# A change to a kernel

A Trainium2 kernel in raw Bass. Each change is traced through the code before it is run; then its result is given, and at the end why.

## The inputs

From the reference program:

~~~python
kernel_name = 'mk_adj_resnorm_d2_adj_r2_372e08'
_drawn_inputs = setup_inputs
def setup_inputs(seed: int=0):
    np.random.seed(seed)
    _w = jnp.asarray
    def _rec_inputs():
        import jax
        import jax.numpy as jnp
        _gk = jax.random.key(seed)
        x = -0.0004776 + 1.001 * jax.random.normal(jax.random.fold_in(_gk, 1), (1354, 512), jnp.float32)
        _a = jax.random.bernoulli(jax.random.fold_in(_gk, 2), 0.0118168, (1354, 1354))
        _a = jnp.logical_or(_a, jnp.eye(1354, dtype=bool))
        _af = _a.astype(jnp.float32)
        adj = _af
        return (x, adj)
    x, adj = _rec_inputs()
    def _L0_gnn_setup():
        import jax, jax.numpy as jnp
        import numpy as np
        N, H, E, HEADS = (1500, 512, 10000, 8)
        DK = H // HEADS
        key = jax.random.key(seed)
        k1, k2, k3, k4 = jax.random.split(key, 4)
        inst_feature = jax.random.normal(k1, (N, H), dtype=jnp.float32)
        rel_pair_index = jax.random.randint(k2, (E, 2), 0, N, dtype=jnp.int64)
        agg = jnp.zeros((N, N), dtype=jnp.float32)
        agg = agg.at[rel_pair_index[:, 0], rel_pair_index[:, 1]].set(1.0)
        agg = agg.at[jnp.arange(N), jnp.arange(N)].set(1.0)
        std = float(np.sqrt(2.0 / (H + DK)))
        Wq = jax.random.normal(k3, (H, H), dtype=jnp.float32) * std
        Wk = jax.random.normal(k4, (H, H), dtype=jnp.float32) * std
        bq = jnp.zeros((H,), dtype=jnp.float32)
        bk = jnp.zeros((H,), dtype=jnp.float32)
        return {'inst_feature': inst_feature, 'aggregator_matrix': agg, 'rel_pair_index': rel_pair_index, 'Wq': Wq, 'bq': bq, 'Wk': Wk, 'bk': bk}
    _L0_gnn_all = _L0_gnn_setup()
    _L0_gnn_in = {k: v for k, v in _L0_gnn_all.items() if k in ('rel_pair_index', 'Wq', 'bq', 'Wk', 'bk')}
    del _L0_gnn_all
    def _L1_gnn_setup():
        import jax, jax.numpy as jnp
        import numpy as np
        N = 4096
        D = 512
        def adjacent_mat(adj):
            adj = adj + jnp.eye(adj.shape[0], dtype=adj.dtype)
            deg = jnp.sum(adj, axis=1)
            dinv = jnp.where(deg > 0, deg ** (-0.5), 0.0).astype(adj.dtype)
            return dinv[:, None] * adj * dinv[None, :]
        key = jax.random.key(seed)
        k1, k2 = jax.random.split(key)
        x = jax.random.normal(k1, (N, D), dtype=jnp.float32)
        Coefficient2 = 1e-08 * jnp.ones((N, N), dtype=jnp.float32)
        A = jax.random.uniform(k2, (N, N), dtype=jnp.float32)
        return {'x': x, 'Coefficient2': Coefficient2, 'A': A}
    _L1_gnn_all = _L1_gnn_setup()
    _L1_gnn_in = {k: v for k, v in _L1_gnn_all.items() if k in ()}
    del _L1_gnn_all
    return {'x': x, 'adj': adj, 'L0_gnn_rel_pair_index': _L0_gnn_in['rel_pair_index'], 'L0_gnn_Wq': _L0_gnn_in['Wq'], 'L0_gnn_bq': _L0_gnn_in['bq'], 'L0_gnn_Wk': _L0_gnn_in['Wk'], 'L0_gnn_bk': _L0_gnn_in['bk']}
def setup_inputs(seed=0):
    import zlib
    import numpy as np
    out = dict(_drawn_inputs(seed))
    spreads = {'L0_gnn_bq': (0.0, 0.8), 'L0_gnn_bk': (0.0, 0.8)}
    factors = {'L0_gnn_Wq': 4.81, 'L0_gnn_Wk': 4.595}
    for name, (base, spread) in spreads.items():
        noise = np.random.default_rng([zlib.crc32(name.encode()), seed]).standard_normal(out[name].shape)
        drawn = base * np.exp(spread * noise) if base else spread * noise
        out[name] = jnp.asarray(drawn.astype(out[name].dtype))
    for name, factor in factors.items():
        out[name] = (out[name] * factor).astype(out[name].dtype)
    return out
~~~

## The kernel

This version passes the check below. Parts that the changes do not touch are left out, as marked.

~~~python
import concourse.bass as bass
from concourse import mybir
from concourse.alu_op_type import AluOpType as ALU
from contextlib import ExitStack
import numpy as np
ACT = mybir.ActivationFunctionType
AX = mybir.AxisListType
f32, bf16, f16, i32 = mybir.dt.float32, mybir.dt.bfloat16, mybir.dt.float16, mybir.dt.int32
P = 128
N, H = 1354, 512
HEADS = 8
DK = H // HEADS
E = 10000
C = -(-N // P)
NP = C * P
TAIL = N - (C - 1) * P
EC = -(-E // P)
EFULL = E // EC
EREST = E - EFULL * EC
HC = H // P
# ... lines 21 to 23 left out
E_ZERO = float(np.exp(-DIAG))
FAR = 1e30
XS, ZS = 2048.0, 64.0
EXPONENT = 0x7F800000
# ... lines 28 to 35 stand in the diff
EX_S, EX_0, EX_D, EX_ONE, EX_FIRST, EX_N = 0, HEADS, 2 * HEADS, 3 * HEADS, 3 * HEADS + 1, 3 * HEADS + 2
class Steps:
    def __init__(self, eng, sem, base=0, by=1):
        self.eng, self.sem, self.base, self.by, self.n = eng, sem, base, by, 0
    def __call__(self, instruction):
# ... lines 41 to 47 stand in the diff
        ctx.enter_context(nc.allow_non_contiguous_dma(reason="the adjacency's diagonal"))
        def sb(name, shape, dt):
            return ctx.enter_context(nc.sbuf_tensor(name, shape, dt))
        def sem(name):
            return ctx.enter_context(nc.semaphore(name))
        at = sb("at", [P, C, NP], f16)
        bm = sb("bm", [P, C, NP], f16)
        xs = sb("xs", [P, C, H], f32)
# ... lines 56 to 58 left out
        gath = sb("gath", [P, 2, H], f32)
        gath_u = sb("gath_u", [P, HU], f32)
        gath_t = sb("gath_t", [P, 2, HC, P], f32)
        biases = sb("biases", [1, 2, H], f32)
        slot_cols = sb("slot_cols", [P, P, ECP], f16)
        xt = work[:, 0:2 * C * H].rearrange("p (s c d) -> p s c d", s=2, c=C)
        onehot = work[:, 0:ECP * P].rearrange("p (s c) -> p s c", c=ECP)
        words = work[:, :].bitcast(f32)
        rows_e = words[:, ECP * P // 2:ECP * P // 2 + NP]
        diag = words[:, 0:10 * P].rearrange("p (h s) -> p h s", h=10)
        far = words[:, 10 * P:18 * P].rearrange("p (h s) -> p h s", h=HEADS)
        prod = words[:, 18 * P:18 * P + H]
        k_sb = words[:, 18 * P + H:18 * P + 2 * H]
        zt = u[:, :, :].rearrange("p c d -> p (c d)")[:, 0:C * H].bitcast(f16).rearrange("p (s c d) -> p s c d", s=2, c=C)
        stg = stage[:, :].rearrange("p (s n) -> p s n", s=STAGES)
        w_sb = stage[:, 0:2 * HC * H].rearrange("p (w c n) -> p w c n", w=2, c=HC)
        ident = sb("ident", [P, P], f32)
        ident16 = sb("ident16", [P, P], f16)
# ... lines 77 to 89 left out
        code = sb("code", [P, EC, 3], f16)
# ... lines 91 to 97 left out
        slots = sb("slots", [P, EC, 5], f32)
        scores = sb("scores", [P, EC, HEADS], f32)
        exps = sb("exps", [P, EC, EX_N], f32)
        so = sb("so", [P, 5], f32)
        so_i = sb("so_i", [P, 2], i32)
        other = sb("other", [P, 2], f32)
        ahead = sb("ahead", [P, 1], f32)
        earlier = sb("earlier", [P, 4], f32)
# ... lines 106 to 109 left out
        s8 = sb("s8", [P, HEADS], f32)
# ... lines 111 to 120 left out
        coef = sb("coef", [P, 4], f32)
        one_z = sb("one_z", [P, C], f32)
        one_c = sb("one_c", [P, C], f32)
        one_x = sb("one_x", [P, C], f32)
        a_ii = sb("a_ii", [P, C], f32)
        row3 = sb("row3", [P, C, 3], f32)
        row_a = sb("row_a", [P, C], f32)
        deg = sb("deg", [P, C], f32)
# ... lines 129 to 147 stand in the diff
        stage_in = [sem(f"stage_in{i}") for i in range(STAGES)]
        at_even = sem("at_even")
# ... lines 150 to 155 left out
        peak_found = sem("peak_found")
# ... lines 157 to 160 left out
        x_hi = sem("x_hi")
        x_lo = sem("x_lo")
# ... lines 163 to 169 stand in the diff
        v_step = sem("v_step")
        v_passed = sem("v_passed")
# ... lines 172 to 175 left out
        u_stored = sem("u_stored")
# ... lines 177 to 185 stand in the diff
        l1_turned_sb = sem("l1_turned_sb")
# ... lines 187 to 189 left out
        l1_tile = sem("l1_tile")
# ... lines 191 to 196 left out
        l2_arg = sem("l2_arg")
# ... lines 198 to 204 stand in the diff
        l3_sum = sem("l3_sum")
# ... lines 206 to 217 stand in the diff
        bx_done = sem("bx_done")
# ... lines 219 to 224 stand in the diff
        std1 = sem("std1")
        scaled = sem("scaled")
        out_done = sem("out_done")
        x_rows = x[0:(C - 1) * P, :].rearrange("(c p) d -> p c d", p=P)
# ... lines 229 to 234 left out
        def _(sp):
            sp.wait_ge(pads, 1)
            sp.dma_start(raw[0:EFULL, :, :], pairs[0:EFULL * EC, :].rearrange("(p c) two -> p c two", c=EC)).then_inc(pairs_in, 16)
# ... lines 238 to 245 stand in the diff
                    sp.wait_ge(at_odd if j % 2 else at_even, j // 2 + 1)
                rows = P if k < C - 1 else TAIL
                sp.dma_start(stg[0:rows, k % STAGES, 0:N], adj_t[k * P:k * P + rows, :]).then_inc(stage_in[k % STAGES], 16)
            sp.dma_start(a_ii[:, 0:C - 1].rearrange("p (c o) -> p c o", o=1), bass.AP(tensor=adj_t.tensor, offset=0, ap=[[N + 1, P], [P * (N + 1), C - 1], [1, 1]])).then_inc(aii_in, 16)
            sp.dma_start(a_ii[0:TAIL, C - 1:C],
                         bass.AP(tensor=adj_t.tensor, offset=(C - 1) * P * (N + 1), ap=[[N + 1, TAIL], [1, 1]])).then_inc(aii_in, 16)
            sp.dma_start(biases[0:1, 0, :], bq.rearrange("(o n) -> o n", o=1)).then_inc(bias_in, 16)
            sp.dma_start(biases[0:1, 1, :], bk.rearrange("(o n) -> o n", o=1)).then_inc(bias_in, 16)
            sp.wait_ge(at_even, (C + 1) // 2)
# ... lines 255 to 268 left out
        def _(pool):
# ... lines 270 to 282 left out
            pool.iota(slot_id[:, :], pattern=[[P, EC]], base=0, channel_multiplier=1, **imp).then_inc(consts, 1)
# ... lines 284 to 286 left out
            for c in range(EC):
                pool.indirect_dma_start(out=kept[:, c:c + 1], out_offset=None, in_=adj_flat,
                                        in_offset=bass.IndirectOffsetOnAxis(ap=at_idx[:, c:c + 1], axis=0)).then_inc(kept_in, 16)
            def pool_wait(signal, value):
# ... lines 291 to 313 stand in the diff
            act.wait_ge(scale_ready, 1)
            for k in range(C):
                act.activation(xt[:, 0, k, :], xs[:, k, :], ACT.Copy, scale=scale[:, 0:1]).then_inc(x_hi, 1)
                if k % 2 == 0:
# ... lines 318 to 321 left out
                    act.activation(at[0:rows, k, 0:N], stg[0:rows, k % STAGES, 0:N], ACT.Copy).then_inc(at_even, 1)
            def ax_evacuate(i, bank):
                act.wait_ge(ax_done, i + 1)
                act.activation(u[:, i, 0:H], ps[:, bank, :], ACT.Copy, scale=scale[:, 1:2]).then_inc(ax_out, 1)
            def adj_rows(r):
                for n, (lo, hi) in enumerate(PIECES):
# ... lines 328 to 346 stand in the diff
                    act.wait_ge(l1_turned, 2 * t + w + 1)
                    act.activation(gath_t[:, 1 - w, :, :], ps[:, 4 - w, :].rearrange("p (c s) -> p c s", c=HC),
                                   ACT.Copy).then_inc(l1_turned_sb, 1)
                act.wait_ge(l1_k, t + 1)
                act.activation(k_sb, ps[:, 6, :], ACT.Copy).then_inc(l1_k_sb, 1)
# ... lines 352 to 364 stand in the diff
                               scale=dinv_z[:, i:i + 1]).then_inc(zt_hi, 1)
            for i in range(C):
                act.wait_ge(var1, i + 1)
                act.activation(std[:, i:i + 1], mv[:, i, 1:2], ACT.Sqrt, bias=eps_c[:, 0:1]).then_inc(std1, 1)
        @block.tensor
        def _(pe):
            def together(bank_free, ready, matrix, terms, done):
                def k_step(k, first, last):
                    ready(k)
                    for i in GROUP_A:
                        if first:
                            bank_free(i)
                        for s in range(2):
                            m = pe.matmul(ps[:, i, :], matrix[:, k, i * P:(i + 1) * P], terms[:, s, k, :],
                                          start=first and s == 0, stop=last and s == 1)
                        if last:
                            m.then_inc(done, 1)
                k_step(0, True, False)
# ... lines 383 to 399 stand in the diff
            pe.wait_ge(pads, 7)
            pe.wait_ge(scale_found, 1)
            pe.matmul(ps[:, 7, P:P + 2], ones[0:1, :], peak_i[0:1, 2:4].bitcast(f32), start=True, stop=True).then_inc(scale_row, 1)
            for k in range(C):
                pe.wait_ge(x_lo, k + 1)
                pe.wait_ge(at_odd if k % 2 else at_even, k // 2 + 1)
                for i in GROUP_A:
                    for s in range(2):
                        m = pe.matmul(ps[:, i, :], at[:, k, i * P:(i + 1) * P], xt[:, s, k, :],
# ... lines 409 to 428 stand in the diff
            tiles = loop_tiles(pe)
# ... lines 430 to 444 stand in the diff
                    for c in range(HC):
                        m = pe.matmul(ps[:, 5 + w, :], gath_t[:, w, c, :], w_sb[:, w, c, :], start=False, stop=(c == HC - 1))
                    m.then_inc(done, 1)
                pe.wait_ge(l1_tile, t + 1)
            with pe.Fori(0, tiles) as t:
                with pe.Fori(0, tiles) as o:
                    pe.wait_ge(id_diag, t * tiles + o + 1)
                    pe.matmul(ps[:, 7, 0:2 * P], ones[:, :], words[:, 8 * P:10 * P], start=True, stop=True).then_inc(id_row, 1)
                    pe.wait_ge(s_diag, t * tiles + o + 1)
# ... lines 454 to 477 stand in the diff
            dve.memset(raw[:, :, :], N).then_inc(pads, 1)
            dve.memset(xs[:, C - 1, :], 0.0).then_inc(pads, 1)
            dve.memset(a_ii[:, :], 0.0).then_inc(pads, 1)
            dve.memset(eps_c[:, :], EPS).then_inc(pads, 1)
            dve.memset(at[:, C - 1, :], 0.0).then_inc(pads, 1)
# ... lines 483 to 488 stand in the diff
            dve.wait_ge(pairs_in, 32)
            main(dve.tensor_copy(pf[:, :, :], raw[:, :, :]))
            main(dve.tensor_scalar(pg[:, :, :], pf[:, :, :], 0.0, float(N), ALU.is_lt, ALU.mult))
            main(dve.tensor_tensor(pf[:, :, :], pf[:, :, :], pg[:, :, :], ALU.add))
# ... lines 493 to 497 left out
            main(dve.scalar_tensor_tensor(ok2[:, :], pf[:, :, 1], float(N), pf[:, :, 0], ALU.mult, ALU.add))
            dve.tensor_tensor(at_idx[:, :], ok2[:, :], ok[:, :], ALU.mult).then_inc(idx_ready, 1)
# ... lines 500 to 511 stand in the diff
            dve.wait_ge(scale_row, 1)
            dve.tensor_copy(scale[:, :], ps[:, 7, P:P + 2]).then_inc(scale_ready, 1)
            dve.wait_ge(scale_ready, 1)
            for k in range(C):
                if k % 2:
                    dve.wait_ge(stage_in[k % STAGES], 16 * (k // STAGES + 1))
                    dve.tensor_copy(at[:, k, 0:N], stg[:, k % STAGES, 0:N]).then_inc(at_odd, 1)
                dve.wait_ge(x_hi, k + 1)
                dve.scalar_tensor_tensor(xt[:, 1, k, :], xs[:, k, :], scale[:, 0:1], xt[:, 0, k, :],
                                         ALU.mult, ALU.subtract).then_inc(x_lo, 1)
# ... lines 522 to 528 stand in the diff
                                              ALU.mult, ALU.add))
            main(dve.tensor_reduce(row_a[:, :], row3[:, :, :], AX.X, ALU.add))
            dve.wait_ge(aii_in, 32)
            dve.tensor_scalar(deg[:, :], deg[:, :], 0.5, 1.0, ALU.mult, ALU.add).then_inc(deg_ready, 1)
            main(dve.tensor_tensor(row_a[:, :], row_a[:, :], a_ii[:, :], ALU.subtract))
            main(dve.tensor_copy(u[:, :, H], row_a[:, :]))
            dve.tensor_copy(u[:, :, H + 1], a_ii[:, :]).then_inc(counts_ready, 1)
            main(dve.tensor_scalar(one_c[:, :], row_a[:, :], E_ZERO, 1.0, ALU.mult, ALU.add))
            main(dve.reciprocal(one_z[:, :], one_c[:, :]))
# ... lines 538 to 553 stand in the diff
            dve.tensor_copy(total16[:, :], rank[:, EC - 1:EC]).then_inc(base_in, 1)
            dve.wait_ge(base_done, 1)
            main(dve.tensor_copy(base[:, :], ps[:, 5, 0:2]))
            main(dve.scalar_tensor_tensor(rank[:, :], rank[:, :], base[:, 0:1], ok[:, :], ALU.add, ALU.mult))
            main(dve.tensor_scalar(count_i[:, 0:1], base[:, 1:2], 1.0, float(P - 1), ALU.max, ALU.add))
            dve.tensor_scalar(tiles_i[:, :], count_i[:, 0:1], 7, None, ALU.logical_shift_right).then_inc(tiles_ready, 1)
            tiles = loop_tiles(dve)
            def held(t, table):
                return table[:, bass.ds(t, 1), :].rearrange("p o f -> p (o f)")
            def spread(columns, n):
# ... lines 564 to 590 stand in the diff
                dve.tensor_copy(s8[:, :], held(t, scores)).then_inc(l2_step, 1)
# ... lines 592 to 595 left out
                dve.sem_inc(v_passed, 1)
                with dve.Fori(0, tiles) as o:
# ... lines 598 to 611 left out
                    dve.scalar_tensor_tensor(same_row[:, :], slot_col[:, :], ahead[:, :], same_row[:, :], ALU.is_lt, ALU.mult,
                                             accum_out=earlier[:, 2:3]).then_inc(row_step, 1)
                    one.n += 1
                    one(dve.scalar_tensor_tensor(same_key[:, :], slot_col[:, :], ahead[:, :], same_key[:, :], ALU.is_lt, ALU.mult,
                                                 accum_out=earlier[:, 3:4]))
# ... lines 617 to 625 left out
                dve.tensor_tensor(ex[:, EX_S:EX_S + HEADS], s8[:, :], m8[:, :], ALU.subtract).then_inc(l2_step, 1)
# ... lines 627 to 629 left out
                dve.sem_inc(l2_arg, 1)
                step(dve.tensor_scalar(ex[:, EX_ONE:EX_ONE + 1], earlier[:, 1:2], 0.0, so[:, USED:USED + 1], ALU.is_equal, ALU.mult))
                step(dve.tensor_scalar(ex[:, EX_FIRST:EX_FIRST + 1], earlier[:, 0:1], 0.0, so[:, USED:USED + 1], ALU.is_equal, ALU.mult))
                dve.wait_ge(l2_exp, t + 1)
                step(dve.tensor_scalar(ex[:, EX_S:EX_S + HEADS], ex[:, EX_S:EX_S + HEADS], ex[:, EX_ONE:EX_ONE + 1], None, ALU.mult))
# ... lines 635 to 643 stand in the diff
                step.n += 2
                step(dve.tensor_copy(ex[:, :], held(t, exps)))
                dve.wait_ge(l3_row, t + 1)
                dve.sem_inc(v_passed, 1)
                with dve.Fori(0, tiles) as o:
                    turn = t * tiles + o
                    one = Steps(dve, sum_step, turn * SUM_STEPS)
                    dve.tensor_copy(ex_other[:, :], held(o, exps)).then_inc(sum_step, 1)
# ... lines 652 to 672 left out
                dve.scalar_tensor_tensor(coef[:, 1:2], wcd[:, 1:2], ex[:, EX_ONE:EX_ONE + 1], wcd[:, 0:1], ALU.mult, ALU.subtract).then_inc(l3_step, 1)
                dve.tensor_scalar(coef[:, 2:3], wcd[:, 1:2], alone[:, 2:3], ex[:, EX_FIRST:EX_FIRST + 1], ALU.subtract, ALU.mult).then_inc(l3_step, 1)
                step.n += 2
                step(dve.tensor_scalar(coef[:, 3:4], wcd[:, 2:3], alone[:, 1:2], ex[:, EX_FIRST:EX_FIRST + 1], ALU.subtract, ALU.mult))
                step(dve.scalar_tensor_tensor(coef[:, 3:4], coef[:, 2:3], gath_u[:, H + 1:H + 2], coef[:, 3:4], ALU.mult, ALU.subtract))
                dve.wait_ge(l3_obj, 16 * t + 16)
# ... lines 679 to 712 stand in the diff
                                             zt[:, 0, i, :], ALU.mult, ALU.subtract)
                m.then_inc(zt_lo, 1)
                if i in GROUP_B:
                    dve.wait_ge(zt_lo, i + 1)
                    dve.sem_inc(late_free, 1)
            for i in range(C):
                dve.wait_ge(y_done, i + 1)
                dve.scalar_tensor_tensor(xs[:, i, :], ps[:, i if i in GROUP_A else 6 + (i + 1) % 2, :], 1.0 / ZS, xs[:, i, :],
                                         ALU.mult, ALU.add).then_inc(y_added, 1)
# ... lines 722 to 749 left out
~~~

## The check

Each version is built for the chip and then run in the instruction-level simulator with its race detector on. The run must end, and the outputs must be finite and agree with the reference within bounds. A version can fail by a data race, a semaphore race, a deadlock, NaN or inf, wrong values, a read of memory that it has not written, or a refusal by the build. The simulator fills memory that was never written with NaN and refuses most reads of bytes that still belong to an earlier tile.

## Change 1, to the kernel above

~~~diff
--- before.py
+++ after.py
@@ -28,8 +28,8 @@
 TOP = 127 + 14 + 127
 GROUP_A = list(range(0, 6))
 GROUP_B = list(range(6, C))
+HALF = 6
 PIECES = [(0, 4), (4, 8), (8, C)]
-BATCHES = [[0], [1, 2], [3, 4, 5], list(range(6, C))]
 ECP = EC + EC % 2
 HU = H + 2
 SUB, OBJ, USED, SUB1, KEY = range(5)
@@ -41,7 +41,7 @@
         instruction.then_inc(self.sem, self.by)
         self.n += self.by
         self.eng.wait_ge(self.sem, self.base + self.n)
-LOOP1_STEPS, LOOP2_STEPS, ROW_STEPS, LOOP3_STEPS, SUM_STEPS = 10, 12, 12, 20, 3
+PACK_STEPS, SCORE_STEPS, LOOP2_STEPS, ROW_STEPS, LOOP3_STEPS, SUM_STEPS = 5, 3, 12, 12, 20, 3
 def build(nc, x, adj_t, pairs, wq_t, bq, wk_t, bk, out):
     ctx = ExitStack()
     with ctx:
@@ -129,19 +129,21 @@
         dinv = sb("dinv", [P, C], f32)
         dinv_x = sb("dinv_x", [P, C], f32)
         dinv_z = sb("dinv_z", [P, C], f32)
-        peak = sb("peak", [P, 2], f32)
+        peak = sb("peak", [P, 4], f32)
         peak_i = sb("peak_i", [1, 4], i32)
         scale = sb("scale", [P, 2], f32)
         stats = sb("stats", [P, C, 6], f32)
         mv = sb("mv", [P, C, 2], f32)
         std = sb("std", [P, C], f32)
         rstd = sb("rstd", [P, C], f32)
+        nmr = sb("nmr", [P, C], f32)
+        warm = sb("warm", [P, 1], f32)
         eps_c = sb("eps_c", [P, 1], f32)
         ps = ctx.enter_context(nc.psum_tensor("ps", [P, 8, 512], f32))
         u_rows = nc.dram_tensor("u_rows", [N, HU], f32).ap()
         pads = sem("pads")
         pairs_in = sem("pairs_in")
-        x_in = sem("x_in")
+        x_in = [sem("x_in0"), sem("x_in1")]
         aii_in = sem("aii_in")
         bias_in = sem("bias_in")
         w_in = sem("w_in")
@@ -163,7 +165,7 @@
         ax_done = sem("ax_done")
         ax_out = sem("ax_out")
         a_piece = sem("a_piece")
-        a_out = sem("a_out")
+        piece_free = sem("piece_free")
         bm_ready = sem("bm_ready")
         deg_ready = sem("deg_ready")
         root_ready = sem("root_ready")
@@ -177,9 +179,11 @@
         one_ready = sem("one_ready")
         x_scaled = sem("x_scaled")
         l1_step = sem("l1_step")
+        score_step = sem("score_step")
         l1_onehot = sem("l1_onehot")
         l1_packed = sem("l1_packed")
-        l1_idx = sem("l1_idx")
+        l1_slots = sem("l1_slots")
+        idx_taken = sem("idx_taken")
         l1_sub = sem("l1_sub")
         l1_obj = sem("l1_obj")
         l1_turned = sem("l1_turned")
@@ -198,7 +202,6 @@
         l2_exp = sem("l2_exp")
         l3_step = sem("l3_step")
         sum_step = sem("sum_step")
-        l3_idx = sem("l3_idx")
         l3_diag = sem("l3_diag")
         l3_row = sem("l3_row")
         l3_same = sem("l3_same")
@@ -206,12 +209,14 @@
         l3_sub = sem("l3_sub")
         l3_obj = sem("l3_obj")
         l3_u = sem("l3_u")
-        l3_v = sem("l3_v")
         l3_done = sem("l3_done")
         l3_added = sem("l3_added")
         l3_tile = sem("l3_tile")
+        last_done = sem("last_done")
+        last_added = sem("last_added")
         var0 = sem("var0")
         std0 = sem("std0")
+        nmr_ready = sem("nmr_ready")
         x1_ready = sem("x1_ready")
         xt_hi = sem("xt_hi")
         xt_lo = sem("xt_lo")
@@ -219,6 +224,7 @@
         zt_hi = sem("zt_hi")
         zt_lo = sem("zt_lo")
         y_done = sem("y_done")
+        warmed = sem("warmed")
         y_added = sem("y_added")
         late_free = sem("late_free")
         var1 = sem("var1")
@@ -238,8 +244,9 @@
             sp.dma_start(raw[EFULL:EFULL + 1, 0:EREST, :],
                          pairs[EFULL * EC:E, :].rearrange("(p c) two -> p c two", p=1)).then_inc(pairs_in, 16)
             sp.wait_ge(pads, 4)
-            sp.dma_start(xs[:, 0:C - 1, :], x_rows).then_inc(x_in, 16)
-            sp.dma_start(xs[0:TAIL, C - 1, :], x[(C - 1) * P:N, :]).then_inc(x_in, 16)
+            sp.dma_start(xs[:, 0:HALF, :], x_rows[:, 0:HALF, :]).then_inc(x_in[0], 16)
+            sp.dma_start(xs[:, HALF:C - 1, :], x_rows[:, HALF:C - 1, :]).then_inc(x_in[1], 16)
+            sp.dma_start(xs[0:TAIL, C - 1, :], x[(C - 1) * P:N, :]).then_inc(x_in[1], 16)
             for k in range(C):
                 if k >= STAGES:
                     j = k - STAGES
@@ -291,23 +298,26 @@
                 pool.wait_ge(signal, value)
                 pool.sem_inc(pool_passed, 1)
             tiles = loop_tiles(pool)
+            def take_indices(t, n):
+                pool.tensor_copy(so_i[:, :], slots[:, bass.ds(t, 1), 0:2].rearrange("p o f -> p (o f)")).then_inc(idx_taken, 1)
+                pool_wait(idx_taken, n)
+            def gather_x(w, done):
+                pool.indirect_dma_start(out=gath[:, w, :], out_offset=None, in_=x,
+                                        in_offset=bass.IndirectOffsetOnAxis(ap=so_i[:, w:w + 1], axis=0)).then_inc(done, 16)
             with pool.Fori(0, tiles) as t:
-                pool_wait(l1_idx, t + 1)
-                pool.indirect_dma_start(out=gath[:, 0, :], out_offset=None, in_=x,
-                                        in_offset=bass.IndirectOffsetOnAxis(ap=so_i[:, 0:1], axis=0)).then_inc(l1_sub, 16)
-                pool.indirect_dma_start(out=gath[:, 1, :], out_offset=None, in_=x,
-                                        in_offset=bass.IndirectOffsetOnAxis(ap=so_i[:, 1:2], axis=0)).then_inc(l1_obj, 16)
+                pool_wait(l1_slots, t + 1)
+                take_indices(t, t + 1)
+                gather_x(1, l1_obj)
+                gather_x(0, l1_sub)
                 pool_wait(l1_tile, t + 1)
             pool.wait_ge(u_stored, 16 * C)
             pool.sem_inc(pool_passed, 1)
             with pool.Fori(0, tiles) as t:
-                pool_wait(l3_idx, t + 1)
+                take_indices(t, tiles + t + 1)
                 pool.indirect_dma_start(out=gath_u[:, :], out_offset=None, in_=u_rows,
                                         in_offset=bass.IndirectOffsetOnAxis(ap=so_i[:, 0:1], axis=0)).then_inc(l3_u, 16)
-                pool.indirect_dma_start(out=gath[:, 1, :], out_offset=None, in_=x,
-                                        in_offset=bass.IndirectOffsetOnAxis(ap=so_i[:, 1:2], axis=0)).then_inc(l3_obj, 16)
-                pool.indirect_dma_start(out=gath[:, 0, :], out_offset=None, in_=x,
-                                        in_offset=bass.IndirectOffsetOnAxis(ap=so_i[:, 0:1], axis=0)).then_inc(l3_sub, 16)
+                gather_x(1, l3_obj)
+                gather_x(0, l3_sub)
                 pool_wait(l3_tile, t + 1)
         @block.scalar
         def _(act):
@@ -328,19 +338,20 @@
                     q = 3 * r + n
                     act.wait_ge(a_piece, q + 1)
                     act.activation(bm[:, r, lo * P:hi * P], ps[:, 6 + q % 2, 0:(hi - lo) * P], ACT.Copy,
-                                   accum_out=row3[:, r, n:n + 1]).then_inc(a_out, 1)
+                                   accum_out=row3[:, r, n:n + 1]).then_inc(piece_free, 1)
             for i in GROUP_A:
                 ax_evacuate(i, i)
-            adj_rows(0)
-            for i in GROUP_B:
+            for m, i in enumerate(GROUP_B[:-1]):
+                for r in range(3 * m, min(3 * m + 3, C)):
+                    adj_rows(r)
                 ax_evacuate(i, i - GROUP_B[0])
-                adj_rows(2 * (i - GROUP_B[0]) + 1)
-                adj_rows(2 * (i - GROUP_B[0]) + 2)
+            act.wait_ge(one_ready, 1)
+            for i in range(C):
+                act.activation(xs[:, i, :], xs[:, i, :], ACT.Copy, scale=one_x[:, i:i + 1]).then_inc(x_scaled, 1)
             act.wait_ge(deg_ready, 1)
             act.activation(std[:, :], deg[:, :], ACT.Sqrt).then_inc(root_ready, 1)
-            act.wait_ge(one_ready, 1)
-            for i in range(C):
-                act.activation(xs[:, i, :], xs[:, i, :], ACT.Copy, scale=one_x[:, i:i + 1]).then_inc(x_scaled, 1)
+            ax_evacuate(C - 1, GROUP_B[-1] - GROUP_B[0])
+            act.activation(warm[:, :], eps_c[:, :], ACT.Exp).then_inc(warmed, 1)
             tiles = loop_tiles(act)
             with act.Fori(0, tiles) as t:
                 for w in range(2):
@@ -352,13 +363,14 @@
             with act.Fori(0, tiles) as t:
                 act.wait_ge(l2_arg, t + 1)
                 act.activation(ex[:, 0:3 * HEADS], ex[:, 0:3 * HEADS], ACT.Exp).then_inc(l2_exp, 1)
-            for b, batch in enumerate(BATCHES):
-                lo, hi = batch[0], batch[-1] + 1
-                act.wait_ge(var0, b + 1)
-                act.activation(std[:, lo:hi], mv[:, lo:hi, 1], ACT.Sqrt, bias=eps_c[:, 0:1]).then_inc(std0, 1)
-                for i in batch:
-                    act.wait_ge(x1_ready, i + 1)
-                    act.activation(xt[:, 0, i, :], xs[:, i, :], ACT.Copy, scale=dinv_x[:, i:i + 1]).then_inc(xt_hi, 1)
+            act.activation(warm[:, :], warm[:, :], ACT.Sqrt).then_inc(warmed, 1)
+            for i in range(C):
+                act.wait_ge(var0, i + 1)
+                act.activation(std[:, i:i + 1], mv[:, i, 1:2], ACT.Sqrt, bias=eps_c[:, 0:1]).then_inc(std0, 1)
+                act.wait_ge(nmr_ready, i + 1)
+                act.activation(xs[:, i, :], xs[:, i, :], ACT.Identity, scale=rstd[:, i:i + 1], bias=nmr[:, i:i + 1]).then_inc(x1_ready, 1)
+                act.wait_ge(x1_ready, i + 1)
+                act.activation(xt[:, 0, i, :], xs[:, i, :], ACT.Copy, scale=dinv_x[:, i:i + 1]).then_inc(xt_hi, 1)
             for i in range(C):
                 act.wait_ge(bx_done, i + 1)
                 act.activation(zt[:, 0, i, :], ps[:, i if i in GROUP_A else 6 + i % 2, :], ACT.Copy,
@@ -383,17 +395,22 @@
                 with pe.Fori(1, C - 1) as k:
                     k_step(k, False, False)
                 k_step(C - 1, False, True)
-            def in_turn(bank_free, bank_of, matrix, terms, done, beside=None):
-                with pe.Fori(GROUP_B[0], C) as i:
+            def in_turn(first, last, bank_free, bank_of, matrix, terms, done, beside=None):
+                def one_chunk(i):
                     bank_free(i)
                     for k in range(C):
                         for s in range(2):
                             m = pe.matmul(ps[:, bass.ds(bank_of(i), 1), :].rearrange("p o d -> p (o d)"),
                                           matrix[:, k, bass.ts(i, P)], terms[:, s, k, :],
                                           start=(k == 0 and s == 0), stop=(k == C - 1 and s == 1))
+                        if beside and k < C - 1:
+                            beside(i, k)
                     m.then_inc(done, 1)
-                    if beside:
-                        beside(i)
+                if last - first == 1:
+                    one_chunk(first)
+                else:
+                    with pe.Fori(first, last) as i:
+                        one_chunk(i)
             pe.wait_ge(consts, 7)
             pe.wait_ge(peak_found, 1)
             pe.transpose(ps[0:1, 7, 0:P], peak[:, 0:1], ident[:, :]).then_inc(peak_row, 1)
@@ -409,20 +426,23 @@
                                       start=(k == 0 and s == 0), stop=(k == C - 1 and s == 1))
                     if k == C - 1:
                         m.then_inc(ax_done, 1)
-            def adj_rows(r, odd, wait):
-                for n, (lo, hi) in enumerate(PIECES):
-                    wait(n)
-                    for j in range(lo, hi):
-                        m = pe.matmul(ps[:, 6 + (odd + n) % 2, (j - lo) * P:(j - lo + 1) * P],
-                                      at[:, j, bass.ts(r, P)], ident16[:, :], start=True, stop=True)
-                    m.then_inc(a_piece, 1)
-            adj_rows(0, 0, lambda n: pe.wait_ge(a_out, 1) if n == 2 else None)
-            def two_rows(i):
-                m = i - GROUP_B[0]
-                adj_rows(2 * m + 1, 1, lambda n: pe.wait_ge(a_out, 6 * m + 2 + n))
-                adj_rows(2 * m + 2, 0, lambda n: pe.wait_ge(a_out, 6 * m + 5 + n))
-            in_turn(lambda i: pe.wait_ge(ax_out, i - GROUP_B[0] + 1), lambda i: i - GROUP_B[0],
-                    at, xt, ax_done, beside=two_rows)
+            def adj_piece(i, k):
+                m, a, n = i - GROUP_B[0], k // 3, k % 3
+                if k >= 3 * min(3, C - 3 * m if isinstance(m, int) else 3):
+                    return
+                lo, hi = PIECES[n]
+                pe.wait_ge(piece_free, 9 * m + 3 * a + n + 1)
+                for j in range(lo, hi):
+                    piece = pe.matmul(ps[:, bass.ds((i + a + n) % 2 + 6, 1), (j - lo) * P:(j - lo + 1) * P].rearrange("p o d -> p (o d)"),
+                                      at[:, j, bass.ts(3 * m + a, P)], ident16[:, :], start=True, stop=True)
+                piece.then_inc(a_piece, 1)
+            def ax_bank(i):
+                return i - GROUP_B[0]
+            def ax_free(i):
+                pe.wait_ge(ax_out, ax_bank(i) + 1)
+            in_turn(GROUP_B[0], C - 2, ax_free, ax_bank, at, xt, ax_done, beside=adj_piece)
+            in_turn(C - 2, C - 1, ax_free, ax_bank, at, xt, ax_done, beside=adj_piece)
+            in_turn(C - 1, C, ax_free, ax_bank, at, xt, ax_done)
             pe.wait_ge(base_in, 1)
             pe.matmul(ps[:, 5, 0:1], above16[:, :], total16[:, :], start=True, stop=True)
             pe.matmul(ps[:, 5, 1:2], ones16[:, :], total16[:, :], start=True, stop=True).then_inc(base_done, 1)
@@ -430,15 +450,17 @@
             with pe.Fori(0, tiles) as t:
                 pe.wait_ge(l1_onehot, t + 1)
                 for c in range(EC):
-                    m = pe.matmul(ps[:, 2, 0:3], onehot[:, :, c], code[:, c, :], start=(c == 0), stop=(c == EC - 1))
+                    m = pe.matmul(ps[:, 7, 0:3], onehot[:, :, c], code[:, c, :], start=(c == 0), stop=(c == EC - 1))
                 m.then_inc(l1_packed, 1)
+            pe.wait_ge(w_in, 32)
+            pe.wait_ge(bias_in, 32)
+            pe.wait_ge(ax_out, C)
+            with pe.Fori(0, tiles) as t:
                 for w, got in ((1, l1_obj), (0, l1_sub)):
                     pe.wait_ge(got, 16 * t + 16)
                     for c in range(HC):
-                        m = pe.transpose(ps[:, 3 + w, c * P:(c + 1) * P], gath[:, w, c * P:(c + 1) * P], ident[:, :])
+                        m = pe.transpose(ps[:, 2 + w, c * P:(c + 1) * P], gath[:, w, c * P:(c + 1) * P], ident[:, :])
                     m.then_inc(l1_turned, 1)
-                pe.wait_ge(w_in, 32)
-                pe.wait_ge(bias_in, 32)
                 for n, (w, done) in enumerate(((1, l1_k), (0, l1_q))):
                     pe.matmul(ps[:, 5 + w, :], ones[0:1, :], biases[0:1, w, :], start=True, stop=False)
                     pe.wait_ge(l1_turned_sb, 2 * t + 1 + n)
@@ -454,24 +476,27 @@
                     for g in range(2):
                         m = pe.matmul(ps[:, 3 + g, :], ones[:, :], words[:, g * 512:(g + 1) * 512], start=True, stop=True)
                     m.then_inc(s_row, 1)
+            def scatter(done, added, before):
+                for c in range(C):
+                    if c >= 6:
+                        pe.wait_ge(added, before + c - 5)
+                    pe.matmul(ps[:, c % 6, :], rows_e[:, c * P:(c + 1) * P], prod, start=True, stop=True).then_inc(done, 1)
             with pe.Fori(0, tiles) as t:
+                with pe.If(t > 0):
+                    scatter(l3_done, l3_added, C * t)
                 pe.wait_ge(l3_diag, t + 1)
                 pe.matmul(ps[:, 7, 0:P], ones[:, :], diag[:, 8, :], start=True, stop=True).then_inc(l3_row, 1)
                 with pe.Fori(0, tiles) as o:
                     pe.wait_ge(l3_same, t * tiles + o + 1)
                     pe.matmul(ps[:, 6, 0:EX_N], same[:, :], ex_other[:, :], start=True, stop=True).then_inc(l3_sum, 1)
-                pe.wait_ge(l3_v, t + 1)
-                for c in range(C):
-                    if c >= 6:
-                        pe.wait_ge(l3_added, C * t + c - 5)
-                    pe.matmul(ps[:, c % 6, :], rows_e[:, c * P:(c + 1) * P], prod, start=True, stop=True).then_inc(l3_done, 1)
-                pe.wait_ge(l3_tile, t + 1)
+            pe.wait_ge(l3_tile, tiles)
+            scatter(last_done, last_added, 0)
             pe.wait_ge(bm_ready, 1)
             together(lambda i: None, lambda k: pe.wait_ge(xt_lo, k + 1), bm, xt, bx_done)
-            in_turn(lambda i: pe.wait_ge(late_free, i - GROUP_B[0] + 1), lambda i: i % 2 + 6, bm, xt, bx_done)
+            in_turn(GROUP_B[0], C, lambda i: pe.wait_ge(late_free, i - GROUP_B[0] + 1), lambda i: i % 2 + 6, bm, xt, bx_done)
             together(lambda i: pe.wait_ge(zt_lo, i + 1), lambda k: pe.wait_ge(zt_lo, k + 1), at, zt, y_done)
-            in_turn(lambda i: pe.wait_ge(late_free, i - GROUP_B[0] + len(GROUP_B) + 1), lambda i: (i + 1) % 2 + 6,
-                    at, zt, y_done)
+            in_turn(GROUP_B[0], C, lambda i: pe.wait_ge(late_free, i - GROUP_B[0] + len(GROUP_B) + 1),
+                    lambda i: (i + 1) % 2 + 6, at, zt, y_done)
         @block.vector
         def _(dve):
             main = Steps(dve, v_step)
@@ -483,6 +508,9 @@
             dve.memset(at[:, 0:C - 1, N:NP], 0.0).then_inc(pads, 1)
             dve.memset(ones[:, :], 1.0).then_inc(pads, 1)
             dve.sem_inc(late_free, 2)
+            dve.sem_inc(piece_free, 2)
+            dve.sem_inc(l3_done, C)
+            dve.sem_inc(l3_added, C)
             main(dve.memset(ones16[:, :], 1.0))
             main(dve.memset(onecol[:, :], 1.0))
             main(dve.memset(rank16[:, :], 0.0))
@@ -500,12 +528,18 @@
             main(dve.tensor_tensor(code[:, :, 0], pf[:, :, 0], ok[:, :], ALU.mult))
             main(dve.tensor_tensor(code[:, :, 1], pf[:, :, 1], ok[:, :], ALU.mult))
             main(dve.tensor_copy(code[:, :, 2], ok[:, :]))
-            dve.wait_ge(x_in, 32)
-            dve.tensor_reduce(peak[:, 0:1], xs[:, :, :].rearrange("p c d -> p (c d)"), AX.X, ALU.max,
-                              apply_absolute_value=True).then_inc(peak_found, 1)
+            dve.wait_ge(x_in[0], 16)
+            dve.tensor_reduce(peak[:, 1:2], xs[:, 0:HALF, :].rearrange("p c d -> p (c d)"), AX.X, ALU.max,
+                              apply_absolute_value=True).then_inc(v_step, 1)
+            dve.wait_ge(x_in[1], 32)
+            dve.tensor_reduce(peak[:, 2:3], xs[:, HALF:C, :].rearrange("p c d -> p (c d)"), AX.X, ALU.max,
+                              apply_absolute_value=True).then_inc(v_step, 1)
+            main.n += 2
+            dve.wait_ge(v_step, main.n)
+            dve.tensor_tensor(peak[:, 0:1], peak[:, 1:2], peak[:, 2:3], ALU.max).then_inc(peak_found, 1)
             dve.wait_ge(peak_row, 1)
-            main(dve.tensor_reduce(peak[0:1, 1:2], ps[0:1, 7, 0:P], AX.X, ALU.max))
-            main(dve.tensor_scalar(peak_i[:, 0:1], peak[0:1, 1:2].bitcast(i32), EXPONENT, None, ALU.bitwise_and))
+            main(dve.tensor_reduce(peak[0:1, 3:4], ps[0:1, 7, 0:P], AX.X, ALU.max))
+            main(dve.tensor_scalar(peak_i[:, 0:1], peak[0:1, 3:4].bitcast(i32), EXPONENT, None, ALU.bitwise_and))
             main(dve.tensor_scalar(peak_i[:, 1:2], peak_i[:, 0:1], float(32 << 23), None, ALU.max))
             main(dve.tensor_scalar(peak_i[:, 2:3], peak_i[:, 1:2], -1.0, float(TOP << 23), ALU.mult, ALU.add))
             dve.tensor_scalar(peak_i[:, 3:4], peak_i[:, 1:2], float((254 - TOP) * (1 << 23)), None, ALU.add).then_inc(scale_found, 1)
@@ -522,7 +556,7 @@
             dve.wait_ge(consts, 7)
             main(dve.tensor_copy(slot_cols[:, :, :], slot_row[:, :].rearrange("p (s o) -> p s o", o=1).to_broadcast([P, P, ECP])))
             for r in range(C):
-                dve.wait_ge(a_out, 3 * r + 3)
+                dve.wait_ge(piece_free, 3 * r + 5)
                 main(dve.scalar_tensor_tensor(bm[:, r, :], bm[:, r, :], 1.0, at[:, r, :], ALU.mult, ALU.add,
                                               accum_out=deg[:, r:r + 1]))
                 main(dve.scalar_tensor_tensor(bm[:, r, r * P:(r + 1) * P], ident16[:, :], 2.0, bm[:, r, r * P:(r + 1) * P],
@@ -538,16 +572,6 @@
             main(dve.tensor_scalar(one_c[:, :], one_z[:, :], E_ZERO, None, ALU.mult))
             main(dve.tensor_tensor(one_x[:, :], one_c[:, :], a_ii[:, :], ALU.mult))
             dve.scalar_tensor_tensor(one_x[:, :], one_z[:, :], 1.0, one_x[:, :], ALU.add, ALU.subtract).then_inc(one_ready, 1)
-            dve.wait_ge(root_ready, 1)
-            main(dve.reciprocal(dinv[:, :], std[:, :]))
-            main(dve.tensor_scalar(dinv_x[:, :], dinv[:, :], XS, None, ALU.mult))
-            dve.tensor_scalar(dinv_z[:, :], dinv[:, :], 0.5 * ZS / XS, None, ALU.mult).then_inc(bm_ready, 1)
-            for i in range(C):
-                dve.wait_ge(ax_out, i + 1)
-                dve.wait_ge(x_scaled, i + 1)
-                dve.scalar_tensor_tensor(xs[:, i, :], u[:, i, 0:H], one_c[:, i:i + 1], xs[:, i, :],
-                                         ALU.mult, ALU.add).then_inc(v_step, 1)
-                main.n += 1
             dve.wait_ge(kept_in, 16 * EC)
             main(dve.scalar_tensor_tensor(ok[:, :], kept[:, :], 1.0, ok[:, :], ALU.is_equal, ALU.mult))
             main(dve.tensor_tensor_scan(rank[:, :], onecol[:, :], ok[:, :], 0.0, ALU.mult, ALU.add))
@@ -564,27 +588,43 @@
                 return columns.rearrange("p (h o) -> p h o", o=1).to_broadcast([P, n, P])
             def eyes(n):
                 return ident[:, :].rearrange("p (o s) -> p o s", o=1).to_broadcast([P, n, P])
+            dve.wait_ge(ax_done, C)
             with dve.Fori(0, tiles) as t:
-                step = Steps(dve, l1_step, t * LOOP1_STEPS)
+                step = Steps(dve, l1_step, t * PACK_STEPS)
                 step(dve.tensor_copy(rank16[:, 0:EC], rank[:, :]))
                 dve.tensor_tensor(onehot, rank16[:, :].rearrange("p (o c) -> p o c", o=1).to_broadcast([P, P, ECP]),
                                   slot_cols[:, :, :], ALU.is_equal).then_inc(l1_onehot, 1)
                 step(dve.tensor_scalar(rank[:, :], rank[:, :], -float(P), None, ALU.add))
                 dve.wait_ge(l1_packed, t + 1)
-                step(dve.tensor_copy(so[:, 0:3], ps[:, 2, 0:3]))
-                dve.tensor_copy(so_i[:, :], so[:, 0:2]).then_inc(l1_idx, 1)
-                step(dve.tensor_scalar(other[:, 0:1], so[:, SUB:SUB + 1], so[:, USED:USED + 1], None, ALU.add))
-                step(dve.tensor_scalar(so[:, SUB1:SUB1 + 1], other[:, 0:1], -1.0, None, ALU.add))
-                step(dve.scalar_tensor_tensor(so[:, KEY:KEY + 1], so[:, SUB:SUB + 1], float(N), so[:, OBJ:OBJ + 1],
-                                              ALU.mult, ALU.add))
-                step(dve.tensor_copy(held(t, slots), so[:, :]))
+                step(dve.tensor_copy(so[:, 0:3], ps[:, 7, 0:3]))
+                dve.scalar_tensor_tensor(so[:, KEY:KEY + 1], so[:, SUB:SUB + 1], float(N), so[:, OBJ:OBJ + 1],
+                                         ALU.mult, ALU.add).then_inc(l1_step, 1)
+                step.n += 1
+                step(dve.tensor_scalar(so[:, SUB1:SUB1 + 1], so[:, SUB:SUB + 1], so[:, USED:USED + 1], -1.0, ALU.add, ALU.add))
+                dve.tensor_copy(held(t, slots), so[:, :]).then_inc(l1_slots, 1)
+                assert step.n == PACK_STEPS, step.n
+                dve.wait_ge(l1_slots, t + 1)
+            dve.wait_ge(root_ready, 1)
+            main(dve.reciprocal(dinv[:, :], std[:, :]))
+            main(dve.tensor_scalar(dinv_x[:, :], dinv[:, :], XS, None, ALU.mult))
+            dve.tensor_scalar(dinv_z[:, :], dinv[:, :], 0.5 * ZS / XS, None, ALU.mult).then_inc(bm_ready, 1)
+            for i in range(C):
+                dve.wait_ge(ax_out, i + 1)
+                dve.wait_ge(x_scaled, i + 1)
+                dve.scalar_tensor_tensor(xs[:, i, :], u[:, i, 0:H], one_c[:, i:i + 1], xs[:, i, :],
+                                         ALU.mult, ALU.add).then_inc(v_step, 1)
+                main.n += 1
+            with dve.Fori(0, tiles) as t:
+                step = Steps(dve, score_step, t * SCORE_STEPS)
+                step(dve.tensor_copy(so[:, :], held(t, slots)))
                 dve.wait_ge(l1_q, t + 1)
                 dve.wait_ge(l1_k_sb, t + 1)
                 step(dve.tensor_tensor(prod, ps[:, 5, :], k_sb, ALU.mult))
                 step(dve.tensor_reduce(s8[:, :], prod.rearrange("p (h d) -> p h d", h=HEADS), AX.X, ALU.add))
-                step(dve.tensor_scalar(held(t, scores), s8[:, :], 1.0 / float(DK) ** 0.5, so[:, USED:USED + 1], ALU.mult, ALU.mult))
-                assert step.n == LOOP1_STEPS, step.n
-                dve.sem_inc(l1_tile, 1)
+                dve.tensor_scalar(held(t, scores), s8[:, :], 1.0 / float(DK) ** 0.5, so[:, USED:USED + 1],
+                                  ALU.mult, ALU.mult).then_inc(l1_tile, 1)
+                assert step.n == SCORE_STEPS, step.n
+                dve.wait_ge(l1_tile, t + 1)
             with dve.Fori(0, tiles) as t:
                 step = Steps(dve, l2_step, t * LOOP2_STEPS)
                 dve.tensor_copy(so[:, :], held(t, slots)).then_inc(l2_step, 1)
@@ -635,9 +675,14 @@
                 step(dve.tensor_copy(held(t, exps), ex[:, :]))
                 assert step.n == LOOP2_STEPS, step.n
             with dve.Fori(0, tiles) as t:
+                with dve.If(t > 0):
+                    for c in range(C):
+                        dve.wait_ge(l3_done, C * t + c + 1)
+                        dve.tensor_tensor(xs[:, c, :], xs[:, c, :], ps[:, c % 6, :], ALU.subtract).then_inc(l3_added, 1)
+                    dve.wait_ge(l3_added, C * t + C)
+                    dve.sem_inc(v_passed, 1)
                 step = Steps(dve, l3_step, t * LOOP3_STEPS)
                 step(dve.tensor_copy(so[:, :], held(t, slots)))
-                dve.tensor_copy(so_i[:, :], so[:, 0:2]).then_inc(l3_idx, 1)
                 dve.tensor_scalar(diag[:, 8, :], ident[:, :], so[:, SUB1:SUB1 + 1], None, ALU.mult).then_inc(l3_diag, 1)
                 dve.tensor_scalar(rows_e, node_row[:, :], so[:, SUB1:SUB1 + 1], None, ALU.is_equal).then_inc(l3_step, 1)
                 dve.memset(z_sum[:, :], 0.0).then_inc(l3_step, 1)
@@ -679,34 +724,27 @@
                 step(dve.tensor_scalar(prod, gath[:, 1, :], coef[:, 1:2], None, ALU.mult))
                 step(dve.scalar_tensor_tensor(prod, gath_u[:, 0:H], coef[:, 2:3], prod, ALU.mult, ALU.subtract))
                 dve.wait_ge(l3_sub, 16 * t + 16)
-                dve.scalar_tensor_tensor(prod, gath[:, 0, :], coef[:, 3:4], prod, ALU.mult, ALU.subtract).then_inc(l3_v, 1)
-                for c in range(C):
-                    dve.wait_ge(l3_done, C * t + c + 1)
-                    dve.tensor_tensor(xs[:, c, :], xs[:, c, :], ps[:, c % 6, :], ALU.subtract).then_inc(l3_added, 1)
-                dve.wait_ge(l3_added, C * t + C)
+                dve.scalar_tensor_tensor(prod, gath[:, 0, :], coef[:, 3:4], prod, ALU.mult, ALU.subtract).then_inc(l3_tile, 1)
                 assert step.n == LOOP3_STEPS, step.n
-                dve.sem_inc(l3_tile, 1)
-            def statistics(batch):
-                for i in batch:
+            def first_norm(i):
+                dve.wait_ge(std0, i + 1)
+                main(dve.reciprocal(rstd[:, i:i + 1], std[:, i:i + 1]))
+                dve.scalar_tensor_tensor(nmr[:, i:i + 1], mv[:, i, 0:1], -1.0, rstd[:, i:i + 1], ALU.mult, ALU.mult).then_inc(nmr_ready, 1)
+            def low_term(i):
+                dve.wait_ge(xt_hi, i + 1)
+                dve.scalar_tensor_tensor(xt[:, 1, i, :], xs[:, i, :], dinv_x[:, i:i + 1], xt[:, 0, i, :],
+                                         ALU.mult, ALU.subtract).then_inc(xt_lo, 1)
+            for i in range(C + 2):
+                if i < C:
+                    dve.wait_ge(last_done, i + 1)
+                    dve.tensor_tensor(xs[:, i, :], xs[:, i, :], ps[:, i % 6, :], ALU.subtract).then_inc(last_added, 1)
+                    dve.wait_ge(last_added, i + 1)
                     main(dve.bn_stats(stats[:, i, :], xs[:, i, :]))
-                    main(dve.bn_aggr(mv[:, i, :], stats[:, i, :]))
-                dve.sem_inc(var0, 1)
-            def low_terms(batch):
-                for i in batch:
-                    dve.wait_ge(xt_hi, i + 1)
-                    dve.scalar_tensor_tensor(xt[:, 1, i, :], xs[:, i, :], dinv_x[:, i:i + 1], xt[:, 0, i, :],
-                                             ALU.mult, ALU.subtract).then_inc(xt_lo, 1)
-            statistics(BATCHES[0])
-            for b, batch in enumerate(BATCHES):
-                lo, hi = batch[0], batch[-1] + 1
-                dve.wait_ge(std0, b + 1)
-                main(dve.reciprocal(rstd[:, lo:hi], std[:, lo:hi]))
-                for i in batch:
-                    dve.tensor_scalar(xs[:, i, :], xs[:, i, :], mv[:, i, 0:1], rstd[:, i:i + 1],
-                                      ALU.subtract, ALU.mult).then_inc(x1_ready, 1)
-                if b + 1 < len(BATCHES):
-                    statistics(BATCHES[b + 1])
-                low_terms(batch)
+                    dve.bn_aggr(mv[:, i, :], stats[:, i, :]).then_inc(var0, 1)
+                if 1 <= i < C + 1:
+                    first_norm(i - 1)
+                if i >= 2:
+                    low_term(i - 2)
             for i in range(C):
                 dve.wait_ge(zt_hi, i + 1)
                 m = dve.scalar_tensor_tensor(zt[:, 1, i, :], ps[:, i if i in GROUP_A else 6 + i % 2, :], dinv_z[:, i:i + 1],
~~~

### Trace

**1. Hunks in order.**
- Constants: `HALF = 6`, `BATCHES` gone, `LOOP1_STEPS` split into `PACK_STEPS` 5 and `SCORE_STEPS` 3.
- Buffers and semaphores: `peak` to 4 columns; `nmr`, `warm` new; `x_in` a pair; `piece_free`, `l1_slots`, `idx_taken`, `score_step`, `last_*`, `nmr_ready`, `warmed` new.
- SP: x loaded in halves.
- Pool: indices copied from `slots` into `so_i` by Pool itself.
- ACT: three rows of adjacency pieces per late chunk, scaling of `xs` moved, per-chunk norm with `Identity`.
- PE: `in_turn` takes a range, with pieces interleaved between k-steps; the pack matmul moves to bank 7; turned features go to `ps[:, 2 + w]`; scatter deferred one tile.
- DVE: initial increments, peak in halves, packing loop apart from score loop, scatter subtraction deferred, norm pipelined.

**2. Peak.** `x_in[0]` reaches 16 after chunks 0..5, `x_in[1]` reaches 32 after 6..9 and the tail. Columns 1 and 2 are each followed by a `v_step` increment, `main.n += 2`, a wait, then the max into column 0. `peak[0:1, 3:4]` is written and then read under that name. This closes.

**3. Adjacency pieces.** Is the bank agreed? PE uses `(i + a + n) % 2 + 6` with i = m + 6; ACT uses `6 + q % 2` with q = 9m + 3a + n. The parities are equal. PE waits `piece_free >= q + 1`; with the initial 2 this means q - 1 evacuations, so piece q - 2 has left the same bank. First trip: q = 0 waits 1 and q = 1 waits 2, both met by the initial 2; q = 2 waits 3 and needs piece 0. For i = 9, m = 3 and min(3, 11 - 9) = 2 rows, so k = 0..5 gives q = 27..32. ACT loops rows 0..2, 3..5, 6..8, 9..10, which match. DVE waits `3 * r + 5`, 35 for r = 10, which is 33 pieces plus 2. ACT increments only after a PE piece that already waited on DVE's 2, so the increments are ordered. This closes.

**4. Late Ax chunks.** Chunk 10 uses bank 4 and waits `ax_out >= 5`, met by chunks 0..5. ACT evacuates it after scaling `xs` and after `one_ready`; DVE reaches `one_ready` behind the piece evacuations and `aii_in`, neither of which needs chunk 10, so no cycle forms. DVE waits `ax_done >= C` before `onehot` overwrites `xt`. Bank 5 for `base` is reached after `piece_free` 35, later in ACT's strict FIFO than evacuation 5. This closes.

**5. Packing.** Does bank 7 still hold a piece? Piece 31 was in bank 7 and was evacuated before DVE passed 35, hence before `l1_onehot`. Steps: rank16 1, rank 2, copy 3, KEY 4, SUB1 5, equal to `PACK_STEPS`; the copy to `slots` follows a wait for all five. This closes.

**6. Pool indices.** `take_indices` follows `l1_slots`; the gathers wait `idx_taken`, counts t + 1 and then tiles + t + 1. `gath` is refilled in loop 3 only after `l1_tile`, which follows the transposes. This closes.

**7. Turned features.** Old PE line: `pe.transpose(ps[:, 3 + w, c * P:(c + 1) * P], ...)` for w = 1, then w = 0, giving banks 4, then 3. New line: `ps[:, 2 + w, ...]`, giving bank 3 for the object features and bank 2 for the subject features.

Was the reader moved as well? The ACT lines between the hunks are printed and untouched: `act.activation(gath_t[:, 1 - w, :, :], ps[:, 4 - w, :]...`. Its hunk ends at `for w in range(2):`, and the next one begins after `k_sb`.

By hand, t = 0:
- w = 0: `l1_turned >= 1`, ACT reads bank 4 into `gath_t[:, 1]`. Bank 4 was last written by Ax chunk 10.
- w = 1: `l1_turned >= 2`, ACT reads bank 3 into `gath_t[:, 0]`. Bank 3 holds the object features.

So the key projection consumes unscaled sums of Ax, and the query projection consumes object features. Bank 2 is never read here.

**8. How does step 7 show itself?** Is bank 4 unwritten? All of 128 × 512 was written by chunk 10 with `at` padded by zeros, so it is finite. Is there a race? PE waited `ax_out >= C`, so chunk 10 is complete. While ACT reads bank 4, PE writes bank 2 and later bank 6; while ACT reads bank 3, PE writes 6 or 5. Banks 3 and 4 are next written by `s_row`, after `l1_tile`. No access collides, and all counts are met, so no hang. The scores are finite but unrelated to the pairs; the following stage subtracts `m8` before `Exp`. How `m8` is formed is partly left out, so NaN is not wholly excluded.

**9. Score loop.** `prod` and `k_sb` lie over `onehot` (words 0..5119), but PE finishes all packing matmuls before `l1_k`. Three steps match `SCORE_STEPS`. This closes.

**10. Deferred scatter.** At t > 0 PE runs `scatter(l3_done, l3_added, C * t)` with no wait for `l3_tile >= t`; the first six matmuls read `prod` with only the previous `l3_same` behind them, while DVE writes `prod` later than that. With two tiles this is a race. Does a second tile run? Pads are N and must be rejected by `ok`, so indices at or above 1354 appear to be dropped: 10000 × (1354/1500)² ≈ 8150 pairs, at density about 0.0125, gives some 102 kept, standard deviation near 10. That is one tile, so the `If` body is probably skipped. The exact `ok` lines are left out. With one tile, `pe.wait_ge(l3_tile, tiles)` guards `scatter(last_done, ...)`.

**11. Norm pipeline.** `xt[:, 0, 9]` covers words 2304..2559, the first half of `prod`. Can ACT write it while chunk 10's scatter reads? `nmr_ready` 10 comes from `first_norm(9)`, run in trip i = 10 after `last_done` 11. `xt[:, 1, 9]`, over `rows_e`, is written in trip 11. This closes.

**12. Weighing.** The certain fault is step 7: PE writes banks 3 and 2 while ACT still reads 4 and 3, on every schedule. It raises nothing, and it replaces the attention scores of about a hundred pairs. True scores have a spread of tens, so the softmax choice changes for many affected rows, by order one after normalisation and spreading through the adjacency product. The race of step 10 needs a second tile and is unlikely. The forecast is finite wrong values.

Verdict before the run: it gives wrong values (chance of passing: 3 in 100).

### Result

The version failed with a data race.

~~~text
PsumBankConflict: PSUM bank conflict (core 0): DVE READ(ps) and the earlier PE WRITE(ps) both use PSUM bank 5, partitions 0-31, and nothing orders them: the earlier instruction is PE instruction #492 and engine DVE is only synchronized with PE instructions through #475.
Prior Instruction I-1753 :  PE Matmult out=[dt.float32@ps_set+2560:[[4096, 128], [1, 512]]] in=[dt.float16@work_set+5632:[[13056, 128], [1, 512]], dt.float16@bm_set+640:[[15488, 128], [1, 128]]] start_tensor_calc=False stop_tensor_calc=False tile_size=(128, 128) tile_position=(0, 0) 
Current Instruction I-2837 : DVE TensorTensor wait:S[last_done]>=6 out=[dt.float32@xs_set+2560:[[5632, 128], [1, 512]]] in=[dt.float32@xs_set+2560:[[5632, 128], [1, 512]], dt.float32@ps_set+2560:[[4096, 128], [1, 512]]] op=AluOpType.subtract  update:S[last_added]++1
~~~

## Trying a fix

The DVE read is `ps[:, 5, :]` for chunk 5 behind `last_done` 6. The PE write is in `together` with `bm`: offset 2560 is bank 5, `bm` offset 640 is i = 5, `work` offset 5632 is term 1 of k = 0. `lambda i: None` leaves only `xt_lo` 1 and `last_added` 5 ahead of it. DVE signals `xt_lo` 1 in trip 2, but subtracts chunk 5 in trip 5 and chunks 6 to 10, in banks 0 to 4, later. The interleaved norm brought this about. The product must wait for `last_added`: 7 to 11 for banks 0 to 4, so 11 before bank 5. Two neighbouring handovers also need mending: ACT reads banks 4 and 3 although the transposes fill 3 and 2, and the deferred scatter lacks a wait for `l3_tile`.

~~~diff
--- before.py
+++ after.py
@@ -357,5 +357,5 @@
                 for w in range(2):
                     act.wait_ge(l1_turned, 2 * t + w + 1)
-                    act.activation(gath_t[:, 1 - w, :, :], ps[:, 4 - w, :].rearrange("p (c s) -> p c s", c=HC),
+                    act.activation(gath_t[:, 1 - w, :, :], ps[:, 3 - w, :].rearrange("p (c s) -> p c s", c=HC),
                                    ACT.Copy).then_inc(l1_turned_sb, 1)
                 act.wait_ge(l1_k, t + 1)
@@ -484,4 +484,5 @@
             with pe.Fori(0, tiles) as t:
                 with pe.If(t > 0):
+                    pe.wait_ge(l3_tile, t)
                     scatter(l3_done, l3_added, C * t)
                 pe.wait_ge(l3_diag, t + 1)
@@ -493,5 +494,5 @@
             scatter(last_done, last_added, 0)
             pe.wait_ge(bm_ready, 1)
-            together(lambda i: None, lambda k: pe.wait_ge(xt_lo, k + 1), bm, xt, bx_done)
+            together(lambda i: pe.wait_ge(last_added, min(i + 7, C)), lambda k: pe.wait_ge(xt_lo, k + 1), bm, xt, bx_done)
             in_turn(GROUP_B[0], C, lambda i: pe.wait_ge(late_free, i - GROUP_B[0] + 1), lambda i: i % 2 + 6, bm, xt, bx_done)
             together(lambda i: pe.wait_ge(zt_lo, i + 1), lambda k: pe.wait_ge(zt_lo, k + 1), at, zt, y_done)
~~~

Each bank's first `bm` product now follows the subtraction of its last scattered chunk. No cycle forms: DVE's subtractions depend on the scatter and the norm, never on `bx_done`. Moving the ACT reads to banks 3 and 2 restores object and subject features, and `ax_out` has freed both banks. The extra `l3_tile` wait is met by the previous DVE tile. The main risk is a later fault in the norm or the final product that the stop hid. Chance of passing: 84 in 100.

The patched version passed the check.

The pass confirms the three hunks together (not run on a chip); none was tested alone, and the `l3_tile` hunk acts only at t > 0, which a single tile, likely here, never reaches. The waits cure the conflict. Some overlap stays allowed: bank 0's first product waits only for `last_added` 7, when chunks 7 to 10 may still be unread. Bank 5 itself needs only 6; its wait for 11 adds nothing, since bank 4's product, issued before it, already waits for 11. The try's "leaves only" is false: `pe.wait_ge(bm_ready, 1)` and `pe.wait_ge(l3_tile, tiles)` also stand ahead, though neither covers these last subtractions.

## Why change 1 failed

A PSUM bank may be overwritten only after its last reader. Before the change DVE waited for all of `l3_added` before raising `l3_tile`, and PE waited for that in each tile, so the empty `bank_free` was safe.

A chip would be harmed (not run): unread sums can be lost. The Trainium skill's PSUM page says the hardware does not arbitrate bank collisions, so colliding reads return wrong data.

The trace in hindsight. Step 11 went wrong by omission. It checked the SBUF overlap of `xt` with `prod` and `rows_e` and then closed; nothing checked the PSUM banks handed from `ps[:, c % 6, :]` to the `together` call. Listing the chunks still unread when PE leaves the scatter would have shown the gap.

Step 7 found a real second fault, which the patched version mends with `3 - w`. Wrong values are judged only when outputs are compared, while the race stops the run before that, so step 12 ranked the wrong fault first and overlooked this one.

Step 10's missing wait at t > 0 is real on the printed lines, and the patched version adds `pe.wait_ge(l3_tile, t)`.

To carry over. When a change replaces a full wait before a bank-reusing matmul phase by pipelining, list which chunk each PSUM bank still holds and check that the next writer's waits cover its last reader; a `bank_free` that does nothing is safe only while other waits cover those readers.
